# A change to a kernel

A Trainium2 kernel in raw Bass. Each change is traced through the code before it is run; then its result is given, and at the end why.

## The inputs

The reference program's inputs, by name, type and shape:

~~~text
L0_attn_a_x: float32 [4, 1024, 128]
L0_attn_a_Wq: float32 [128, 128]
L0_attn_a_Wk: float32 [128, 128]
L0_attn_a_Wv: float32 [128, 128]
L0_attn_a_Wo: float32 [128, 128]
L0_attn_b_Wq: float32 [128, 128]
L0_attn_b_bq: float32 [128]
L0_attn_b_Wk: float32 [128, 128]
L0_attn_b_bk: float32 [128]
L0_attn_b_Wv: float32 [128, 128]
L0_attn_b_bv: float32 [128]
L0_attn_b_Wa: float32 [16, 128]
L0_attn_b_ba: float32 [16]
L0_attn_b_Wb: float32 [16, 128]
L0_attn_b_bb: float32 [16]
L0_attn_b_conv_q: float32 [128, 1, 4]
L0_attn_b_conv_k: float32 [128, 1, 4]
L0_attn_b_conv_v: float32 [128, 1, 4]
L0_attn_b_Wo: float32 [128, 128]
L0_attn_b_bo: float32 [128]
L0_ffn_gate_w: float32 [128, 8]
L0_ffn_w1: float32 [8, 128, 256]
L0_ffn_w2: float32 [8, 256, 128]
L0_ffn_w3: float32 [8, 128, 256]
~~~

## The kernel

This version passes the check below. Parts that the changes do not touch are left out, as marked.

~~~python
from contextlib import ExitStack
import concourse.bass as bass
from concourse import mybir
F32 = mybir.dt.float32
BF16 = mybir.dt.bfloat16
ALU = mybir.AluOpType
ACT = mybir.ActivationFunctionType
AX = mybir.AxisListType
P = 128
H = 16
D = P // H
B = 4
S = 1024
N = B * S
NT = N // P
TB = S // P
CH = 512
NC_ = N // CH
CT = CH // P
LN_EPS = 1e-5
L2_EPS = 1e-6
NPART = 3
# ... lines 23 to 26 left out
GH = 4
# ... lines 28 to 32 left out
    def __init__(self, eng, sem, start=0):
        self.eng, self.sem, self.n = eng, sem, start
# ... lines 35 to 38 left out
def wait_used(eng, sem, value):
    if not (isinstance(value, int) and value <= 0):
        eng.wait_ge(sem, value)
def repeat(eng, n, body):
    body(0)
    with eng.Fori(1, n) as i:
        body(i)
# ... lines 46 to 53 left out
    def sb(self, name, shape, dt=F32):
        return self.ctx.enter_context(self.nc.sbuf_tensor(f"{self.phase}_{name}", shape, dt))
    def ps(self, name, shape, dt=F32):
        return self.ctx.enter_context(self.nc.psum_tensor(f"{self.phase}_{name}", shape, dt))
    def sem(self, name):
        s = self.ctx.enter_context(self.nc.semaphore(f"{self.phase}_{name}"))
        self.used.append(s)
        return s
    def sems(self, name, n):
        return [self.sem(f"{name}{i}") for i in range(n)]
# ... lines 64 to 78 left out
def load_and_turn_weights(nc, g, ins):
    with ExitStack() as ctx:
# ... lines 81 to 83 left out
        gates = m.sb("gates", [48, P])
# ... lines 85 to 90 left out
        s_small = m.sem("small_loaded")
        s_id0 = m.sem("ident_cleared")
        s_id = m.sem("ident_ready")
        s_sel = m.sem("selectors")
# ... lines 95 to 99 left out
        def _(sp):
# ... lines 101 to 103 left out
            sp.dma_start(gates[0:H, :], ins["b_Wa"]).then_inc(s_w, 16)
            sp.dma_start(gates[32:32 + H, :], ins["b_Wb"]).then_inc(s_w, 16)
            for i, n in enumerate(["b_bq", "b_bk", "b_bv"]):
                sp.dma_start(g.bias_qkv[:, i:i + 1], ins[n].rearrange("(c o) -> c o", o=1)).then_inc(s_small, 16)
            for i, n in enumerate(["b_conv_q", "b_conv_k", "b_conv_v"]):
# ... lines 109 to 117 stand in the diff
            for i in range(B):
                act.dma_start(g.x[:, i * TB:(i + 1) * TB, :], xd[:, i * TB:(i + 1) * TB, :]).then_inc(s_x[i], 16)
        @block.gpsimd
        def _(pool):
            pool.memset(gates[:, :], 0.0).then_inc(s_gates, 1)
            pool.memset(g.bias_ab[:, :], 0.0).then_inc(s_gates, 1)
            pool.memset(g.ident[:, :], 0.0).then_inc(s_id0, 1)
# ... lines 125 to 127 left out
            pool.affine_select(out=g.ident[:, :], in_=g.ident[:, :], compare_op=ALU.not_equal, fill=1.0,
                               base=0, pattern=[[-1, P]], channel_multiplier=1).then_inc(s_id, 1)
            for d in range(D):
                for i, w in enumerate([D / (D - 1), 1.0 / (D - 1)]):
                    v = g.varsel[:, i, 32 * i:32 * i + H]
                    pool.wait_ge(s_sel, 2 * d + i)
                    pool.affine_select(out=v, in_=v, compare_op=ALU.not_equal, fill=w, base=-H * d,
                                       pattern=[[-1, H]], channel_multiplier=1).then_inc(s_sel, 1)
# ... lines 136 to 209 left out
        rest = [m.sb(f"rest_{w}", [P, 2, CH]) for w in "qk"]
# ... lines 211 to 216 left out
        s_xn = m.sems("xn", 2)
# ... lines 218 to 232 left out
        s_out = m.sems("stored", 2)
        s_ones = m.sem("ones")
# ... lines 235 to 258 left out
            def body(i, last):
                for p in range(2):
                    if not (last and p == 1):
                        normalise(i + p, 1 - p)
                    wait_used(act, s_out[p], 16 * NDMA * i)
                    for w in range(2):
                        act.wait_ge(s_proj[w][p], i + 1)
                        wait_used(act, s_var[p], i)
                        act.activation(square[w][:, p, :], ps_qk[w][p][:, :], ACT.Square).then_inc(s_sq[w][p], 1)
                        act.activation(parts[w][:, p, 0, :], ps_qk[w][p][:, :], ACT.Copy).then_inc(s_p1[w][p], 1)
                    for w in range(2):
                        act.wait_ge(s_r[w][p], i + 1)
                        act.activation(parts[w][:, p, 1, :], rest[w][:, p, :], ACT.Copy).then_inc(s_p2[w][p], 1)
                    act.wait_ge(s_var[p], i + 1)
                    act.activation(vparts[:, p, 0, :], ps_var[0:48, :], ACT.Copy).then_inc(s_v1[p], 1)
                    act.wait_ge(s_vr[p], i + 1)
                    act.activation(vparts[:, p, 1, :], vrest[:, p, :], ACT.Copy).then_inc(s_v2[p], 1)
# ... lines 276 to 364 left out
EARLY = 2
def load_terms(sp, g, scr, b, s, i):
    heads, tok, row = slice(s * GH, (s + 1) * GH), slice(b * S, (b + 1) * S), i * NPART * K1
# ... lines 368 to 377 left out
STEPS = GH * TB
HALF = STEPS // 2
N_MAX = B * NQ * STEPS
STRIP = 32
# ... lines 382 to 574 left out
            def body(b, first, last):
                for s in range(NQ):
                    u = NQ * b + s
                    for j in range(2 * STEPS):
                        if j % STEPS == 2 * (HALF - LEAD + 3) and not (last and s == NQ - 1 and j >= STEPS):
                            take_max(2 * u + 1 + j // STEPS)
                        if j in (COPY_AT, COPY_AT + 2) and not (first and s == 0):
                            copy_acc(*prev(b, s), 1, (j - COPY_AT) // 2)
                        if j in (STEPS + COPY_AT, STEPS + COPY_AT + 2):
                            copy_acc(b, s, 0, (j - STEPS - COPY_AT) // 2)
                        act.wait_ge(s_prob, 2 * STEPS * u + j + 1)
                        if j % GH == 0 and not (first and s == 0 and j < PROBS):
                            act.wait_ge(s_pv, 4 * TB * u + 2 * ((j - PROBS) // GH + 1))
                        act.activation(probs[:, j % PROBS, :], ps_prob[:, j % 2, :], ACT.Exp).then_inc(s_exp, 1)
# ... lines 589 to 612 left out
            def body(b, first, last):
                for s in range(NQ):
                    for i in range(STEPS):
                        n = STEPS * (NQ * b + s) + i + HALF + LEAD
                        if n < N_MAX:
                            reduce_max(n)
                        if i == PV_LAG + 3 and not (first and s == 0):
                            normalise(*prev(b, s), 1)
                        if i == STEPS // 2 + PV_LAG + 3:
                            normalise(b, s, 0)
# ... lines 623 to 630 left out
        ps_y = [m.ps(f"ps_y{p}", [P, CH]) for p in range(2)]
# ... lines 632 to 724 left out
PAIRS = E * (E - 1) // 2
# ... lines 726 to 737 left out
    _, values = nc.values_load_multi_w_load_instructions(
        where, engines=[engine], min_val=0, max_val=max(NT * ROW, E * WE),
        skip_runtime_bounds_check_because="the plan is made of counts that the shapes bound")
# ... lines 741 to 746 left out
def moe(nc, g, ins, scr, phase, layer, norm_next, out=None):
# ... lines 748 to 769 left out
        at = m.sb("at", [P, NT, E])
# ... lines 771 to 773 left out
        both = m.sb("both", [P, NT, E])
# ... lines 775 to 780 left out
        base = m.sb("base", [P, PAIRS])
# ... lines 782 to 786 left out
        part = m.sb("part", [P, 2, NT, E])
# ... lines 788 to 818 left out
        ps_y = [m.ps(f"ps_y{i}", [P, CH]) for i in range(2)]
# ... lines 820 to 824 left out
        s_xn = m.sem("xn")
# ... lines 826 to 842 left out
        s_slot = m.sem("slots")
# ... lines 844 to 853 left out
        s_sum = m.sem("y_summed")
# ... lines 855 to 865 left out
        before, total = ps_p[:, 0:PAIRS], ps_p[:, PAIRS:2 * PAIRS]
# ... lines 867 to 1257 left out
def moe_layer(nc, g, ins, scr, phase, layer, norm_next, out=None):
    moe(nc, g, ins, scr, phase + "_moe", layer, norm_next, out)
# ... lines 1260 to 1266 stand in the diff
        UNITS = 3 * HB
# ... lines 1268 to 1281 stand in the diff
        s_xnT = m.sem("xnT")
        s_mm = m.sem("projected")
        s_got = m.sem("u")
        s_gmm = m.sem("gates")
        s_ab = m.sem("ab")
        s_about = m.sem("ab_stored")
        s_tap = m.sem("tap")
        s_y = m.sems("y", 3)
# ... lines 1290 to 1297 stand in the diff
            with eng.Fori(1, B - 1) as b:
                body(b, False)
            body(B - 1, True)
# ... lines 1301 to 1306 left out
        def _(pe):
# ... lines 1308 to 1320 left out
            def gates(b):
                for i in range(HB):
                    wait_used(pe, s_ab, HB * (b - 1) + i + 1)
# ... lines 1324 to 1343 stand in the diff
        def _(act):
            def normalise(b):
                for i in range(HB):
# ... lines 1347 to 1359 left out
            def gates(b):
                wait_used(act, s_about, 32 * b)
                for i in range(HB):
                    act.wait_ge(s_gmm, HB * b + i + 1)
                    act.activation(ab[:, i, :], ps_g[i][:, :], ACT.Identity, bias=g.bias_ab[:, :]).then_inc(s_ab, 1)
# ... lines 1365 to 1376 left out
            def body(b, last):
                if not last:
                    normalise(b + 1)
                gates(b)
                second_silu(b, 0)
                second_silu(b, 1)
                if not last:
                    first_silu(b + 1, 0)
                second_silu(b, 2)
                if not last:
                    first_silu(b + 1, 1)
                    first_silu(b + 1, 2)
            batches(act, body)
        @block.vector
        def _(dve):
# ... lines 1392 to 1396 left out
            def convolve(b, w):
# ... lines 1398 to 1400 left out
                by = g.conv[:, CHANNELS[w], :]
                taps.done(dve.tensor_scalar(y[:, w, :], u[:, w, 0:S], by[:, 0:1], None, ALU.mult))
                for j in range(1, K):
                    ins = dve.scalar_tensor_tensor(out=y[:, w, :], in0=u[:, w, j:j + S],
                                                   scalar=by[:, j:j + 1], in1=y[:, w, :],
                                                   op0=ALU.mult, op1=ALU.add)
# ... lines 1407 to 1426 stand in the diff
                sp.wait_ge(s_ab, HB * (b + 1))
                for i in range(2):
                    sp.dma_start(scr.ab[i][:, b * S:(b + 1) * S],
                                 ab[32 * i:32 * i + H, :, :].rearrange("h i t -> h (i t)")).then_inc(s_about, 16)
            def store_rows(b, w):
                sp.wait_ge(s_z[w], b + 1)
                sp.dma_start(scr.qkv[CHANNELS[w]][:, b * S:(b + 1) * S], z[:, w, :]).then_inc(s_out[w], 16)
            def load_gates(b):
                sp.wait_ge(s_about, 32 * (b + 1))
                for th, lane in lanes_of(b):
                    sp.dma_start(g.ab_lane[lane, :, :],
                                 scr.ab.rearrange("i h (b x t) -> x b h i t", b=B, x=2)[th, b]
                                 ).then_inc(g.s_ablane, 16)
            def load_rows(b, w, dst, sem):
# ... lines 1441 to 1457 stand in the diff
    return [(th, slice(P // 2 * th + H * b, P // 2 * th + H * (b + 1))) for th in range(2)]
L = 8
TH = S // 2
LB = TH // L
R = D // 2
W = P
WB = W // L
NW = S // W
COLS = D * LB
# ... lines 1467 to 1473 stand in the diff
        by_turn = lambda a: a[:, :].rearrange("p (t e c) -> p t e c", t=L, e=D)
        kt, Xwt, Xvt = by_turn(q), by_turn(k_chan), by_turn(a_chan)
        Xt = [Xwt, Xvt]
        Xw = m.sb("Xw", [P, TH, D])
        k_scale = m.sb("k_scale", [P, TH])
        to_end = m.sb("to_end", [P, TH])
# ... lines 1480 to 1485 left out
        weights = dec_and_windows[:, PAIRS_IN * LB:2 * PAIRS_IN * LB]
# ... lines 1487 to 1493 stand in the diff
        whole = m.sb("whole", [P, L, LB])
        bs = ab[:, 0, :].rearrange("p (t c) -> p t c", t=L)
        rest = ab[:, 1, :].rearrange("p (t c) -> p t c", t=L)
        end = m.sb("end", [P, LB])
        decay = m.sb("decay", [P, 2, WB])
        St = m.sb("state", [P, R, D])
        scan = slots[:, 0, :]
        XV_END = 2 * R * W
        P1_END = XV_END + 2 * R * L * (D + 1)
        P2_END = P1_END + R * D * (L + 1)
# ... lines 1504 to 1509 stand in the diff
        ps_X = [[m.ps(f"ps_X{w}{i}", [P, COLS]) for i in range(2)] for w in range(2)]
        ps_norm = ps_M[EARLY_M - 1][:, 0:P]
        s_norm = m.sem("norm")
        s_inv = m.sem("inverse_norm")
        s_turn = m.sem("norms_turned")
        s_rows = m.sem("norm_rows")
        s_nout = m.sem("norms_stored")
        s_ks = m.sem("k_scale_loaded")
        s_one = m.sem("ones")
        s_kt = m.sem("k_by_turn")
        s_vt = m.sem("v_by_turn")
        s_st = m.sem("scale_by_turn")
        s_rest = m.sem("rest_of_block")
        s_toend = m.sem("to_end_in_order")
        s_first = m.sem("first_unknowns")
        s_prod = m.sem("products")
        s_used = m.sem("products_summed")
        s_weighed = m.sem("M_weighed")
        s_solved = m.sems("X_solved", 2)
        s_scaled = m.sem("k_scaled")
        s_kout = m.sem("k_stored")
        s_chain = m.sem("chain")
        s_wready = m.sem("w_in_order")
        s_kready = m.sem("k_decayed")
        s_ready = m.sem("v_in_order")
        s_win = m.sems("window_loaded", 2)
        s_step = m.sems("step", 2)
        s_sig = m.sem("sigmoids")
        s_addend = m.sem("addend")
# ... lines 1539 to 1544 stand in the diff
        block = m.block()
        lanes = [(th, b, slice(HALF * th + H * b, HALF * th + H * (b + 1))) for th in range(2) for b in range(B)]
        NL = len(lanes)
        pieces, number = [], {}
# ... lines 1549 to 1553 left out
        def early(t):
            return min(t - 1, SLOT)
# ... lines 1556 to 1558 left out
        for t in range(1, L):
# ... lines 1560 to 1562 left out
            for w in range(2):
                add_piece(w, t, early(t), t)
            if t + EARLY_M < L:
                for j0, j1 in cuts(t + EARLY_M):
# ... lines 1567 to 1583 stand in the diff
                p = w % 2
                for r in range(2):
# ... lines 1586 to 1605 stand in the diff
                    sp.dma_start(kd[dst, p, :, :], k[src, :, tok]).then_inc(s_win[p], 16)
            def load_v(w):
# ... lines 1608 to 1628 stand in the diff
            store_u(NW - 2)
# ... lines 1630 to 1639 stand in the diff
            pe.transpose(ps_norm[0:NT, :], norm[:, 1, :], g.ident[:, :]).then_inc(s_turn, 1)
            def sum_M(n, t, j0, j1):
                if t == EARLY_M:
                    pe.wait_ge(s_rows, 1)
                wait_used(pe, s_weighed, t - EARLY_M)
# ... lines 1645 to 1649 left out
            def sum_X(n, w, t, j0, j1):
# ... lines 1651 to 1656 left out
                mm.then_inc(s_used, 1)
            for n, (kind, t, j0, j1) in enumerate(pieces):
                if kind == "M":
                    sum_M(n, t, j0, j1)
                else:
                    sum_X(n, kind, t, j0, j1)
        @block.vector
        def _(dve):
            norms = Count(dve, s_inv)
            dve.wait_ge(s_norm, 1)
# ... lines 1667 to 1670 left out
            dve.tensor_copy(norm_rows, ps_norm[0:NT, :]).then_inc(s_rows, 1)
            chain = Count(dve, s_chain)
            every = lambda a, n: a.unsqueeze(1).to_broadcast([P, n, TH])
# ... lines 1674 to 1692 left out
            def multiply_X(w, t, j0, j1):
                n = number[w, t, j0]
                wait_used(dve, s_solved[w], j1 - 1)
                wait_used(dve, s_used, n - SLOTS + 1)
                dve.tensor_tensor(slot_of(n, j0, j1), Xt[w][:, j0:j1, :, :],
                                  M_of(t, j0, j1).unsqueeze(2).to_broadcast([P, j1 - j0, D, LB]), ALU.mult
                                  ).then_inc(s_prod, 1)
            def subtract(w, t):
                dve.wait_ge(s_used, number[w, t, early(t)] + 1)
                dve.wait_ge(s_first, 2 * (t + 1))
                xt = Xt[w][:, t, :, :].rearrange("p e c -> p (e c)")
                dve.tensor_tensor(xt, xt, ps_X[w][t % 2][:, :], ALU.subtract).then_inc(s_solved[w], 1)
            def start_X(t):
                wide = lambda a: a[:, t:t + 1, :].to_broadcast([P, D, LB])
# ... lines 1707 to 1717 stand in the diff
            dve.wait_ge(s_chain, 2)
            for t in range(1, L):
                dve.tensor_tensor(whole[:, t, :], whole[:, t - 1, :], at[:, t, :], ALU.mult).then_inc(s_chain, 1)
                i = L - 1 - t
                dve.tensor_tensor(rest[:, i, :], rest[:, i + 1, :], at[:, i + 1, :], ALU.mult).then_inc(s_chain, 1)
                chain.n = chain.n + 2
                dve.wait_ge(s_chain, chain.n)
# ... lines 1725 to 1759 stand in the diff
                for p in range(2):
                    dve.wait_ge(s_win[p], 16 * LOADS * (i + 1))
                    for c in range(WB):
                        n = WB * (2 * i + p) + c
                        tok = slice(c * L, (c + 1) * L)
# ... lines 1765 to 1790 left out
        def _(act):
            def body(i):
                for p in range(2):
                    act.wait_ge(s_win[p], 16 * LOADS * (i + 1))
                    for c in range(WB):
                        n = WB * (2 * i + p) + c
                        if c == 0:
                            add_x(p, n, c)
                        wait_used(act, s_step[1], STEP * n)
                        if isinstance(n, int) and n == 0:
                            act.wait_ge(s_one, 1)
                        act.activation(p2[:, :, :, L], St[:, :, :], ACT.Copy, scale=decay[:, p, c:c + 1]
# ... lines 1803 to 1808 stand in the diff
                               ).then_inc(sem, 1)
            act.activation(norm[:, :, :], sumsq[:, :, :], ACT.Sqrt).then_inc(s_norm, 1)
            act.wait_ge(g.s_klane, 16 * NL)
            for t in range(EARLY_M):
                turn_lanes(kt, k, t, s_kt)
            act.wait_ge(g.s_ablane, 16 * NL)
            act.activation(at[:, :, :], in_turn(ab[:, 0, :]), ACT.Sigmoid).then_inc(s_sig, 1)
# ... lines 1816 to 1830 left out
            for t in range(L):
                for w, (dst, done) in enumerate(((Xw4, s_wready), (Xv4, s_ready))):
                    if t:
                        act.wait_ge(s_solved[w], t)
# ... lines 1835 to 1839 left out
            def add_x(p, n, c):
                wait_used(act, s_step[1], STEP * (n - 2) + 2)
# ... lines 1842 to 1856 stand in the diff
        xT = m.sb("xT", [P, S])
        ps_k = [m.ps(f"ps_k{p}", [P, S]) for p in range(2)]
# ... lines 1859 to 1869 stand in the diff
        s_qS = m.sem("qS")
# ... lines 1871 to 1881 left out
        def _(sp):
            for b in range(B):
                tok = slice(b * S, (b + 1) * S)
# ... lines 1885 to 1899 stand in the diff
                    pool.wait_ge(s_S, n + 1)
                    wait_used(pool, s_o, n - 1)
                    pool.tensor_tensor(qS[:, e % 2, :], q[:, b * S:(b + 1) * S], St[:, e % 2, :],
# ... lines 1903 to 1911 stand in the diff
                for i in range(2):
                    mm = pe.matmul(ps_k[e % 2][:, i * CH:(i + 1) * CH], spread[:, e, :],
                                   k[:, bass.ds(b * S + i * CH, CH)], start=True, stop=True)
                mm.then_inc(s_k, 1)
            def sum_o(b, e):
                n = D * b + e
                pe.wait_ge(s_qS, n + 1)
# ... lines 1919 to 1958 left out
            turn_x(B - 1)
# ... lines 1960 to 1981 stand in the diff
            def add(b):
                dve.wait_ge(s_y, b + 1)
                for t in range(TB):
# ... lines 1985 to 1990 left out
                for t in range(TB):
# ... lines 1992 to 1998 stand in the diff
                    dve.wait_ge(s_kd, n + 1)
                    wait_used(dve, s_qS, n - 1)
                    dve.tensor_tensor_scan(St[:, e % 2, :], a[:, tok], ps_k[e % 2][:, :], 0.0, ALU.mult,
                                           ALU.add).then_inc(s_S, 1)
                    if e == 3 and b:
                        add(b - 1)
# ... lines 2005 to 2013 stand in the diff
                for i in range(2):
                    ins = act.activation(oT[:, i * CH:(i + 1) * CH], ps_o[:, i * CH:(i + 1) * CH], ACT.Copy)
# ... lines 2016 to 2027 left out
def store(nc, out, x, name):
    with nc.semaphore(name) as s_out, nc.Block() as block:
# ... lines 2030 to 2033 left out
def build(nc, ins, out, stop=None):
    g, scr = Shared(), Shared()
    scr.terms_k = nc.dram_tensor("terms_k", (NPART, K1, H, N), BF16, kind="Internal").ap()
    scr.terms_q = nc.dram_tensor("terms_q", (NPART, N // CH, K1, H, CH), BF16, kind="Internal").ap()
    scr.qkv = [nc.dram_tensor(f"delta_{w}", (P, N), F32, kind="Internal").ap() for w in "qkv"]
    scr.ab = nc.dram_tensor("delta_ab", (2, H, N), F32, kind="Internal").ap()
    scr.k_scale = nc.dram_tensor("delta_k_scale", (N,), F32, kind="Internal").ap()
    scr.k = nc.dram_tensor("delta_k_normed", (P, N), F32, kind="Internal").ap()
    scr.xg = nc.dram_tensor("expert_rows", (N, ROW), F32, kind="Internal").ap()
    scr.xd = nc.dram_tensor("rows_and_out", (N, P), F32, kind="Internal").ap()
    scr.u = nc.dram_tensor("delta_u", (P, N), F32, kind="Internal").ap()
    with ExitStack() as ctx:
        m = Mem(nc, ctx, "all")
        g.x = m.sb("x", [P, NT, P])
        g.ident = m.sb("ident", [P, P])
        g.ones = m.sb("ones", [P, P])
        g.varsel = m.sb("varsel", [P, 2, 48])
        g.wT = m.sb("wT", [P, 8, P])
        g.gatesT = m.sb("gatesT", [P, 48])
# ... lines 2053 to 2059 stand in the diff
        g.s_load = m.sems("terms_loaded", NQ)
        g.s_scat = m.sem("rows_scattered")
# ... lines 2062 to 2067 stand in the diff
        g.stats = m.sb("stats", [P, NT, 6])
        g.rstd = m.sb("rstd", [P, NT])
# ... lines 2070 to 2090 left out
        with ExitStack() as bctx:
            mb = Mem(nc, bctx, "b")
            q_scale = mb.sb("q_scale", [P, NT])
            sumsq = mb.sb("sumsq", [P, 2, NT])
            g.k_lane = mb.sb("k_lane", [P, D, TH])
# ... lines 2096 to 2107 stand in the diff
_INS = ["a_x", "a_Wq", "a_Wk", "a_Wv", "a_Wo", "b_Wq", "b_bq", "b_Wk", "b_bk", "b_Wv", "b_bv", "b_Wa", "b_ba",
        "b_Wb", "b_bb", "b_conv_q", "b_conv_k", "b_conv_v", "b_Wo", "b_bo", "f_gate_w", "f_w1", "f_w2", "f_w3"]
# ... lines 2110 to 2115 left out
    arrays, ins = {}, {}
# ... lines 2117 to 2119 left out
        ins[name] = nc.dram_tensor(f"in_{name}", a.shape, mybir.dt.from_np(a.dtype), kind="ExternalInput").ap()
# ... lines 2121 to 2124 left out
~~~

## The check

Each version is built for the chip and then run in the instruction-level simulator with its race detector on. The run must end, and the outputs must be finite and agree with the reference within bounds. A version can fail by a data race, a semaphore race, a deadlock, NaN or inf, wrong values, a read of memory that it has not written, or a refusal by the build. The simulator fills memory that was never written with NaN and refuses most reads of bytes that still belong to an earlier tile.

## Change 1, to the kernel above

~~~diff
--- before.py
+++ after.py
@@ -109,9 +109,8 @@
                 sp.dma_start(g.conv[:, i, :], ins[n].rearrange("c o k -> c (o k)")).then_inc(s_small, 16)
             sp.dma_start(g.bias_ab[0:H, :], ins["b_ba"].rearrange("(c o) -> c o", o=1)).then_inc(s_small, 16)
             sp.dma_start(g.bias_ab[32:32 + H, :], ins["b_bb"].rearrange("(c o) -> c o", o=1)).then_inc(s_small, 16)
-            sp.dma_start(g.bo_row[:, :], ins["b_bo"].rearrange("(o c) -> o c", o=1)).then_inc(s_small, 16)
             sp.dma_start(g.gate_w[:, :], ins["f_gate_w"]).then_inc(s_small, 16)
-            sp.wait_ge(s_small, 16 * 10)
+            sp.wait_ge(s_small, 16 * 9)
         @block.scalar
         def _(act):
             xd = ins["a_x"].rearrange("b (t p) c -> p (b t) c", p=P)
@@ -1260,7 +1259,7 @@
 K = 4
 LEFT = K // 2
 CHANNELS = (1, 0, 2)
-def project_conv(nc, g, scr, sumsq):
+def project_conv(nc, g, ins, scr, sumsq):
     with ExitStack() as ctx:
         m = Mem(nc, ctx, "conv")
         HB = S // CH
@@ -1268,14 +1267,15 @@
         xn = m.sb("xn", [P, HB, CT, P])
         xnT = m.sb("xnT", [P, HB, CH])
         ab = m.sb("ab", [48, HB, CH])
+        bo = m.sb("bo", [P, P])
         u = m.sb("u", [P, 3, LEFT + S + K - 1 - LEFT])
         y = m.sb("y", [P, 3, S])
+        sq = m.sb("sq", [P, 2, S])
         z = m.sb("z", [P, 3, S])
-        sq = m.sb("sq", [P, 2, S])
         ps_x = [m.ps(f"ps_x{i}", [P, CH]) for i in range(HB)]
         ps = [m.ps(f"ps{i}", [P, CH]) for i in range(3)]
         ps_g = [m.ps(f"ps_g{i}", [48, CH]) for i in range(HB)]
-        ps_s = m.ps("ps_s", [P, 2, TB])
+        ps_s = m.ps("ps_s", [P, 2, NT])
         s_pad = m.sem("padded")
         s_xn = m.sems("xn", HB)
         s_turn = m.sems("turned", HB)
@@ -1290,8 +1290,8 @@
         s_z = m.sems("z", 3)
         s_sq = m.sems("squared", 2)
         s_sum = m.sem("summed")
-        s_ss = m.sem("sums_out")
-        s_out = m.sems("stored", 3)
+        s_bias = m.sem("bias_loaded")
+        s_out = g.s_rows_out
         block = m.block()
         def batches(eng, body):
             body(0, False)
@@ -1324,20 +1324,20 @@
                     pe.matmul(ps_g[i][:, :], g.gatesT[:, :], xnT[:, i, :], start=True, stop=True
                               ).then_inc(s_gmm, 1)
             def sums(b):
-                wait_used(pe, s_ss, b)
                 for w in range(2):
                     pe.wait_ge(s_sq[w], b + 1)
                     for t in range(TB):
-                        mm = pe.matmul(ps_s[:, CHANNELS[w], t:t + 1], sq[:, w, t * P:(t + 1) * P], g.ones[:, 0:1],
+                        mm = pe.matmul(ps_s[:, CHANNELS[w], bass.ds(b * TB + t, 1)], sq[:, w, t * P:(t + 1) * P], g.ones[:, 0:1],
                                        start=True, stop=True)
                 mm.then_inc(s_sum, 1)
             turn(0)
             project(0)
+            gates(0)
             def body(b, last):
-                gates(b)
                 if not last:
                     turn(b + 1)
                     project(b + 1)
+                    gates(b + 1)
                 sums(b)
             batches(pe, body)
         @block.scalar
@@ -1407,20 +1407,24 @@
                     if j < K - 1:
                         taps.done(ins)
                 ins.then_inc(s_y[w], 1)
-            def take_sums(b):
-                dve.wait_ge(s_sum, b + 1)
-                dve.tensor_copy(sumsq[:, :, bass.ds(b * TB, TB)], ps_s[:, :, :]).then_inc(s_ss, 1)
+            def add_bias():
+                dve.wait_ge(s_bias, 16)
+                for i in range(HB):
+                    dve.wait_ge(s_xn[i], B)
+                dve.tensor_tensor(g.x[:, :, :], g.x[:, :, :], bo[:, :].unsqueeze(1).to_broadcast([P, NT, P]), ALU.add)
+            def take_sums():
+                dve.wait_ge(s_sum, B)
+                dve.tensor_copy(sumsq[:, :, :], ps_s[:, :, :])
             take_turned(0)
             def body(b, last):
                 convolve(b, 0)
                 convolve(b, 1)
                 if not last:
                     take_turned(b + 1)
-                if not (isinstance(b, int) and b == 0):
-                    take_sums(b - 1)
                 convolve(b, 2)
             batches(dve, body)
-            take_sums(B - 1)
+            add_bias()
+            take_sums()
         @block.sync
         def _(sp):
             def store_gates(b):
@@ -1441,17 +1445,16 @@
                 sp.wait_ge(s_out[w], 16 * (b + 1))
                 for th, lane in lanes_of(b):
                     sp.dma_start(dst[lane, :, :], of_half(scr.qkv[CHANNELS[w]], th, b)).then_inc(sem, 16)
+            sp.dma_start(bo[:, :], ins["b_bo"].rearrange("(o c) -> o c", o=1).to_broadcast([P, P])).then_inc(s_bias, 16)
             for b in range(B):
                 if b:
                     load_rows(b - 1, 2, g.v_lane, g.s_vlane)
                 store_gates(b)
                 store_rows(b, 0)
+                load_gates(b)
+                load_rows(b, 0, g.k_lane, g.s_klane)
                 store_rows(b, 1)
-                load_rows(b, 0, g.k_lane, g.s_klane)
                 store_rows(b, 2)
-                load_gates(b)
-            sp.wait_ge(s_out[1], 16 * B)
-            sp.wait_ge(s_out[2], 16 * B)
 def of_half(a, th, b):
     return a.rearrange("(h d) (b x t) -> x b h d t", h=H, b=B, x=2)[th, b]
 def lanes_of(b):
@@ -1467,7 +1470,13 @@
 SLOTS = 3
 SLOT = 4
 EARLY_M = 4
-def solve_and_scan(nc, g, scr, sumsq, q_scale, q, k_chan, a_chan):
+def selectors_in(slots):
+    spread = slots[:, 1, 0:D * P].rearrange("p (e c) -> p e c", e=D)
+    gather = slots[:, 1, D * P:2 * D * P].rearrange("p (e h d) -> p e h d", e=D, h=H)
+    same = slots[:, 2, 0:P].rearrange("p (h d) -> p h d", h=H)
+    rowsel = slots[:, 2, P:P + D]
+    return spread, gather, same, rowsel
+def solve_and_scan(nc, g, scr, sumsq, q_scale, q, k_chan, a_chan, slots):
     with ExitStack() as ctx:
         m = Mem(nc, ctx, "solve")
         k, Xv, ab = g.k_lane, g.v_lane, g.ab_lane
@@ -1487,7 +1496,6 @@
         weight_of = lambda t: weights[:, first(t):first(t) + t * LB]
         M = m.sb("M", [P, PAIRS_IN * LB])
         M_of = lambda t, j0, j1: M[:, first(t) + j0 * LB:first(t) + j1 * LB].rearrange("p (j c) -> p j c", c=LB)
-        slots = m.sb("slots", [P, SLOTS, SLOT * COLS])
         at = m.sb("a_by_turn", [P, L, LB])
         bt = m.sb("b_by_turn", [P, L, LB])
         st = m.sb("s_by_turn", [P, L, LB])
@@ -1504,6 +1512,7 @@
         xv = scan[:, 0:XV_END].rearrange("p (p2 r t) -> p p2 r t", p2=2, r=R)
         p1 = scan[:, XV_END:P1_END].rearrange("p (p2 r t e) -> p p2 r t e", p2=2, r=R, t=L)
         p2 = scan[:, P1_END:P2_END].rearrange("p (r e t) -> p r e t", r=R, e=D)
+        spread, gather, same, rowsel = selectors_in(slots)
         norm = sumsq
         norm_rows = m.sb("norm_rows", [NT, P])[:, :]
         ps_M = [m.ps(f"ps_M{i}", [P, COLS]) for i in range(EARLY_M)]
@@ -1539,6 +1548,9 @@
         s_decayed = m.sem("decayed")
         s_uout = m.sems("u_stored", 2)
         s_chan = m.sem("channels_loaded")
+        s_achan = m.sem("decays_loaded")
+        s_same = m.sem("same_head")
+        s_rowsel = m.sem("row_of_head")
         HALF = P // 2
         LOADS = 2 * 4
         STEP = 4
@@ -1567,17 +1579,24 @@
                     add_piece("M", t + EARLY_M, j0, j1)
         def slot_of(n, j0, j1):
             return slots[:, n % SLOTS, 0:(j1 - j0) * COLS].rearrange("p (j e c) -> p j e c", e=D, c=LB)
+        def u_rows(w, dh, b):
+            tok = slice(b * S + w * W, b * S + (w + 1) * W)
+            return scr.u[:, tok].rearrange("(h d) t -> h d t", h=H)[:, dh * R:(dh + 1) * R, :]
+        def u_lanes(w, dh, b):
+            return xv[HALF * dh + H * b:HALF * dh + H * (b + 1), w % 2, :, :]
         @block.sync
         def _(sp):
+            sp.wait_ge(s_rows, 1)
+            sp.dma_start(scr.k_scale.rearrange("(t p) -> t p", p=P), norm_rows).then_inc(s_nout, 16)
+            for w in range(1, 3):
+                sp.wait_ge(g.s_rows_out[w], 16 * B)
             for th, lane in lanes_of(B - 1):
                 sp.dma_start(Xv[lane, :, :], of_half(scr.qkv[2], th, B - 1)).then_inc(g.s_vlane, 16)
-            sp.wait_ge(s_rows, 1)
-            sp.dma_start(scr.k_scale.rearrange("(t p) -> t p", p=P), norm_rows).then_inc(s_nout, 16)
             sp.wait_ge(s_nout, 16)
             for th, b, lane in lanes:
                 sp.dma_start(k_scale[lane, :], scr.k_scale.rearrange("(b x t) -> x b t", b=B, x=2)[th, b]
                              .unsqueeze(0).to_broadcast([H, TH])).then_inc(s_ks, 16)
-            sp.wait_ge(s_scaled, 1)
+            sp.wait_ge(s_scaled, 4)
             for th, b, lane in lanes:
                 sp.dma_start(of_half(scr.k, th, b), k[lane, :, :]).then_inc(s_kout, 16)
             def store_u(w):
@@ -1586,20 +1605,22 @@
                     sp.wait_ge(s_step[r], STEP * WB * (w + 1))
                 for dh in range(2):
                     for b in range(B):
-                        lane = slice(HALF * dh + H * b, HALF * dh + H * (b + 1))
-                        tok = slice(b * S + w * W, b * S + (w + 1) * W)
-                        sp.dma_start(scr.u[:, tok].rearrange("(h d) t -> h d t", h=H)[:, dh * R:(dh + 1) * R, :],
-                                     xv[lane, p, :, :]).then_inc(s_uout[p], 16)
+                        if (w, dh) == (NW - 1, 1):
+                            continue
+                        sp.dma_start(u_rows(w, dh, b), u_lanes(w, dh, b)).then_inc(s_uout[p], 16)
             def window(w):
                 p, t0 = w % 2, w * W % TH
                 src = slice(HALF * (w * W // TH), HALF * (w * W // TH + 1))
                 tok, blocks = slice(t0, t0 + W), slice(t0 // L, t0 // L + WB)
                 return p, src, tok, blocks, [slice(0, HALF), slice(HALF, P)]
+            def load_decay(w):
+                p, src, tok, blocks, both = window(w)
+                for dst in both:
+                    sp.dma_start(decay[dst, p, :], end[src, blocks]).then_inc(s_win[p], 16)
             def load_w(w):
                 p, src, tok, blocks, both = window(w)
                 for dst in both:
                     sp.dma_start(xw[dst, p, :, :], Xw[src, tok, :]).then_inc(s_win[p], 16)
-                    sp.dma_start(decay[dst, p, :], end[src, blocks]).then_inc(s_win[p], 16)
             def load_k(w):
                 p, src, tok, blocks, both = window(w)
                 for dst in both:
@@ -1608,21 +1629,25 @@
                 p, src, tok, blocks, both = window(w)
                 for dh, dst in enumerate(both):
                     sp.dma_start(xv[dst, p, :, :], Xv[src, dh * R:(dh + 1) * R, tok]).then_inc(s_win[p], 16)
+            sp.wait_ge(s_rest, 1)
+            for w in range(2):
+                load_decay(w)
+            sp.wait_ge(s_kready, 4)
+            load_k(0)
             sp.wait_ge(s_wready, 1)
-            for w in range(2):
-                load_w(w)
-            sp.wait_ge(s_kready, 1)
-            for w in range(2):
-                load_k(w)
+            load_w(0)
             sp.wait_ge(s_ready, 1)
-            for w in range(2):
-                load_v(w)
-            sp.dma_start(a_chan[:, :], scr.ab[0].unsqueeze(1).to_broadcast([H, D, N])).then_inc(s_chan, 16)
+            load_v(0)
+            load_k(1)
+            load_w(1)
+            load_v(1)
+            sp.dma_start(a_chan[:, :], scr.ab[0].unsqueeze(1).to_broadcast([H, D, N])).then_inc(s_achan, 16)
             sp.dma_start(q[:, :], scr.qkv[0]).then_inc(s_chan, 16)
             sp.dma_start(k_chan[:, :], scr.k).then_inc(s_chan, 16)
             for w in range(2, NW):
                 store_u(w - 2)
                 sp.wait_ge(s_uout[w % 2], 16 * 2 * B * (w // 2))
+                load_decay(w)
                 load_w(w)
                 load_k(w)
                 load_v(w)
@@ -1630,10 +1655,20 @@
             store_u(NW - 1)
             for p in range(2):
                 sp.wait_ge(s_uout[p], 16 * 2 * B * (NW // 2))
-            sp.wait_ge(s_chan, 48)
+            sp.wait_ge(s_chan, 32)
         @block.gpsimd
         def _(pool):
             pool.memset(St[:, :, :], 0.0).then_inc(s_one, 1)
+            pool.wait_ge(s_used, len(pieces))
+            pool.memset(same[:, :, :], 1.0).then_inc(s_same, 1)
+            pool.wait_ge(s_same, 1)
+            pool.affine_select(out=same[:, :, :], in_=same[:, :, :], compare_op=ALU.is_ge, fill=0.0, base=0,
+                               pattern=[[-D, H], [0, D]], channel_multiplier=1).then_inc(s_same, 1)
+            pool.wait_ge(s_same, 2)
+            pool.affine_select(out=same[:, :, :], in_=same[:, :, :], compare_op=ALU.is_ge, fill=0.0, base=D - 1,
+                               pattern=[[D, H], [0, D]], channel_multiplier=-1).then_inc(s_same, 1)
+            pool.wait_ge(s_same, 3)
+            pool.memset(gather[:, :, :, :], 0.0).then_inc(s_same, 1)
         @block.tensor
         def _(pe):
             pe.wait_ge(s_inv, 2)
@@ -1707,11 +1742,21 @@
                 dve.tensor_tensor(Xwt[:, t, :, :], kt[:, t, :, :], wide(whole), ALU.mult).then_inc(s_first, 1)
                 dve.wait_ge(s_vt, t + 1)
                 dve.tensor_tensor(Xvt[:, t, :, :], Xvt[:, t, :, :], wide(bt), ALU.mult).then_inc(s_first, 1)
-            def in_order(by):
-                return dve.tensor_tensor(k[:, :, :], k[:, :, :], every(by, D), ALU.mult)
+            def quarter(by, i):
+                rows = slice(i * D // 4, (i + 1) * D // 4)
+                return dve.tensor_tensor(k[:, rows, :], k[:, rows, :], every(by, D // 4), ALU.mult)
+            def scale_k(i):
+                dve.wait_ge(s_ks, 16 * NL)
+                dve.wait_ge(s_kt, L)
+                quarter(k_scale[:, :], i).then_inc(s_scaled, 1)
+            def decay_k(i):
+                dve.wait_ge(s_toend, 1)
+                dve.wait_ge(s_kout, 16 * NL)
+                dve.wait_ge(s_scaled, 4)
+                quarter(to_end[:, :], i).then_inc(s_kready, 1)
             for t in range(1, EARLY_M):
                 multiply_M(t)
-            dve.wait_ge(s_sig, 2)
+            dve.wait_ge(s_sig, 1)
             dve.tensor_copy(whole[:, 0, :], at[:, 0, :]).then_inc(s_chain, 1)
             dve.memset(rest[:, L - 1, :], 1.0).then_inc(s_chain, 1)
             chain.n = 2
@@ -1725,35 +1770,41 @@
             dve.tensor_copy(end[:, :], whole[:, L - 1, :]).then_inc(s_rest, 1)
             multiply_M(EARLY_M)
             dve.wait_ge(s_st, 1)
+            dve.wait_ge(s_sig, 2)
             chain.done(dve.tensor_tensor(bs, bt[:, :, :], st[:, :, :], ALU.mult))
             dve.wait_ge(s_rest, 1)
             chain.done(dve.scalar_tensor_tensor(out=whole[:, :, :], in0=whole[:, :, :], scalar=-1.0, in1=bs,
                                                 op0=ALU.mult, op1=ALU.mult))
+            for w in range(1, 3):
+                dve.wait_ge(g.s_rows_out[w], 16 * B)
             start_X(0)
             dve.wait_ge(s_first, 2)
             for t in range(1, L):
                 weigh_M(t)
                 if early(t):
-                    for w in range(2):
-                        multiply_X(w, t, 0, early(t))
+                    multiply_X(0, t, 0, early(t))
+                    if t == 2:
+                        scale_k(0)
+                    multiply_X(1, t, 0, early(t))
                 if t > 1:
                     for w in range(2):
                         subtract(w, t - 1)
-                for w in range(2):
-                    multiply_X(w, t, early(t), t)
+                multiply_X(0, t, early(t), t)
+                if 2 <= t <= 4:
+                    scale_k(t - 1)
+                if t == L - 1:
+                    decay_k(0)
+                multiply_X(1, t, early(t), t)
                 start_X(t)
                 if t + EARLY_M < L:
                     multiply_M(t + EARLY_M)
-                if t == L - 4:
-                    dve.wait_ge(s_ks, 16 * NL)
-                    in_order(k_scale[:, :]).then_inc(s_scaled, 1)
-                if t == L - 2:
-                    dve.wait_ge(s_toend, 1)
-                    dve.wait_ge(s_kout, 16 * NL)
-                    dve.wait_ge(s_scaled, 1)
-                    in_order(to_end[:, :]).then_inc(s_kready, 1)
-            for w in range(2):
-                subtract(w, L - 1)
+            decay_k(1)
+            decay_k(2)
+            subtract(0, L - 1)
+            decay_k(3)
+            subtract(1, L - 1)
+            dve.tensor_reduce(rowsel[:, :], g.ident[:, :].rearrange("p (h e) -> p e h", h=H), AX.X,
+                              ALU.add).then_inc(s_rowsel, 1)
             dve.wait_ge(s_one, 1)
             def body(i):
                 halves = [slice(r * R // 2, (r + 1) * R // 2) for r in range(2)]
@@ -1803,6 +1854,18 @@
                                        ).then_inc(s_decayed, 1)
                         if c + 1 < WB:
                             add_x(p, n + 1, c + 1)
+                        if isinstance(n, int) and n < 2 * WB and c % 2:
+                            prepare_out(p, c // 2)
+            def prepare_out(p, e):
+                if p == 0:
+                    act.wait_ge(s_same, 4)
+                    act.wait_ge(s_rowsel, 1)
+                    act.activation(spread[:, e, :], same.rearrange("p h d -> p (h d)"), ACT.Copy, scale=rowsel[:, e:e + 1])
+                    act.activation(gather[:, e, :, e], same[:, :, e], ACT.Copy)
+                else:
+                    act.wait_ge(s_achan, 16)
+                    piece = slice(e * CH, (e + 1) * CH)
+                    act.activation(a_chan[:, piece], a_chan[:, piece], ACT.Sigmoid)
             in_turn = lambda a: a.rearrange("p (c t) -> p t c", t=L)
             def turn_lanes(dst, lane, t, sem):
                 act.activation(dst[:, t, :, :], lane[:, :, :].rearrange("p e (c t) -> p t e c", t=L)[:, t], ACT.Copy
@@ -1842,15 +1905,16 @@
                 act.activation(p1[:, c % 2, :, :, D], xv[:, p, :, c * L:(c + 1) * L], ACT.Copy
                                ).then_inc(s_addend, 1)
             repeat(act, NW // 2, body)
-def delta_out(nc, g, scr, q_scale, q, k, a):
+            w = NW - 1
+            for r in range(2):
+                act.wait_ge(s_step[r], STEP * WB * (w + 1))
+            for b in range(B):
+                act.dma_start(u_rows(w, 1, b), u_lanes(w, 1, b)).then_inc(s_uout[w % 2], 16)
+def delta_out(nc, g, scr, q_scale, q, k, a, slots):
     with ExitStack() as ctx:
         m = Mem(nc, ctx, "out")
         u = m.sb("u", [P, N])
-        same = m.sb("same", [P, H, D])
-        rowsel = m.sb("rowsel", [P, D])
-        spread = m.sb("spread", [P, D, P])
-        gather = m.sb("gather", [P, D, H, D])
-        bo = m.sb("bo", [P, P])
+        spread, gather, _, _ = selectors_in(slots)
         St = m.sb("St", [P, 2, S])
         qS = m.sb("qS", [P, 2, S])
         oT = m.sb("oT", [P, S])
@@ -1859,11 +1923,6 @@
         ps_o = m.ps("ps_o", [P, S])
         ps_y = [m.ps(f"ps_y{i}", [P, CT, P]) for i in range(2)]
         s_in = m.sems("loaded", 4)
-        s_same = m.sem("same")
-        s_sel = m.sem("selectors")
-        s_bo = m.sem("bo")
-        s_a = m.sem("a_sigmoids")
-        s_bias = m.sem("bias_added")
         s_k = m.sem("k_spread")
         s_kd = m.sem("kd")
         s_S = m.sem("S")
@@ -1885,15 +1944,6 @@
                 sp.dma_start(u[:, tok], scr.u[:, tok]).then_inc(s_in[b], 16)
         @block.gpsimd
         def _(pool):
-            pool.memset(same[:, :, :], 1.0).then_inc(s_same, 1)
-            pool.wait_ge(s_same, 1)
-            pool.affine_select(out=same[:, :, :], in_=same[:, :, :], compare_op=ALU.is_ge, fill=0.0, base=0,
-                               pattern=[[-D, H], [0, D]], channel_multiplier=1).then_inc(s_same, 1)
-            pool.wait_ge(s_same, 2)
-            pool.affine_select(out=same[:, :, :], in_=same[:, :, :], compare_op=ALU.is_ge, fill=0.0, base=D - 1,
-                               pattern=[[D, H], [0, D]], channel_multiplier=-1).then_inc(s_same, 1)
-            pool.wait_ge(s_same, 3)
-            pool.memset(gather[:, :, :, :], 0.0).then_inc(s_same, 1)
             for b in range(B):
                 for e in range(D):
                     n = D * b + e
@@ -1903,9 +1953,6 @@
                                        ALU.mult).then_inc(s_qS, 1)
         @block.tensor
         def _(pe):
-            pe.matmul(ps_y[0][:, 0, :], g.ones[0:1, :], g.bo_row[:, :], start=True, stop=True).then_inc(s_bo, 1)
-            pe.wait_ge(s_sel, 2 * D + 1)
-            pe.wait_ge(s_bias, 1)
             def spread_k(b, e):
                 n = D * b + e
                 wait_used(pe, s_S, n - 1)
@@ -1960,22 +2007,9 @@
             route(B - 1)
         @block.vector
         def _(dve):
-            dve.wait_ge(s_bo, 1)
-            dve.tensor_copy(bo[:, :], ps_y[0][:, 0, :]).then_inc(s_bias, 1)
-            dve.wait_ge(s_bias, 1)
-            dve.tensor_tensor(g.x[:, :, :], g.x[:, :, :], bo[:, :].unsqueeze(1).to_broadcast([P, NT, P]), ALU.add)
-            dve.wait_ge(s_same, 4)
-            dve.tensor_reduce(rowsel[:, :], g.ident[:, :].rearrange("p (h e) -> p e h", h=H), AX.X,
-                              ALU.add).then_inc(s_sel, 1)
-            dve.wait_ge(s_sel, 1)
-            for e in range(D):
-                dve.tensor_scalar(spread[:, e, :], same[:, :, :].rearrange("p h d -> p (h d)"),
-                                  rowsel[:, e:e + 1], None, ALU.mult).then_inc(s_sel, 1)
-                dve.tensor_copy(gather[:, e, :, e], same[:, :, e]).then_inc(s_sel, 1)
-            for b in range(B):
-                dve.wait_ge(s_in[b], 16)
             def spread_u(b, e):
                 n = D * b + e
+                dve.wait_ge(s_in[b], 16)
                 dve.wait_ge(s_k, n + 1)
                 dve.tensor_tensor(ps_k[e % 2][:, :], u[:, b * S:(b + 1) * S], ps_k[e % 2][:, :],
                                   ALU.mult).then_inc(s_kd, 1)
@@ -1992,7 +2026,6 @@
                     bn_stats_of(nc, g, b * TB + t)
             for b in range(B):
                 tok = slice(b * S, (b + 1) * S)
-                dve.wait_ge(s_a, b + 1)
                 for e in range(D):
                     n = D * b + e
                     spread_u(b, e)
@@ -2005,9 +2038,6 @@
             add(B - 1)
         @block.scalar
         def _(act):
-            for b in range(B):
-                tok = slice(b * S, (b + 1) * S)
-                act.activation(a[:, tok], a[:, tok], ACT.Sigmoid).then_inc(s_a, 1)
             for b in range(B):
                 act.wait_ge(s_o, D * (b + 1))
                 wait_used(act, s_y, b)
@@ -2053,7 +2083,6 @@
         g.bias_qkv = m.sb("bias_qkv", [P, 3])
         g.conv = m.sb("conv", [P, 3, K])
         g.bias_ab = m.sb("bias_ab", [48, 1])
-        g.bo_row = m.sb("bo_row", [1, P])
         g.gate_w = m.sb("gate_w", [P, E])
         g.w_all = m.sb("w_all", [P, E, 3 * F])
         g.s_experts = m.sem("experts_loaded")
@@ -2062,6 +2091,7 @@
         g.s_klane = m.sem("k_lanes_loaded")
         g.s_vlane = m.sem("v_lanes_loaded")
         g.s_ablane = m.sem("gate_lanes_loaded")
+        g.s_rows_out = m.sems("channel_rows_stored", 3)
         g.s_back = m.sem("rows_added")
         g.gate_c = m.sb("gate_c", [P, E])
         g.raw = g.wT[:, 0:2, :].rearrange("p w (t e) -> p (w t) e", e=E)
@@ -2096,12 +2126,13 @@
             g.v_lane = mb.sb("v_lane", [P, D, TH])
             g.ab_lane = mb.sb("ab_lane", [P, 2, TH])
             layer_norm_scales(nc, g, "ln_b")
-            project_conv(nc, g, scr, sumsq)
+            project_conv(nc, g, ins, scr, sumsq)
+            slots = mb.sb("slots", [P, SLOTS, SLOT * COLS])
             q = mb.sb("q", [P, N])
             k = mb.sb("k", [P, N])
             a = mb.sb("a", [P, N])
-            solve_and_scan(nc, g, scr, sumsq, q_scale, q, k, a)
-            delta_out(nc, g, scr, q_scale, q, k, a)
+            solve_and_scan(nc, g, scr, sumsq, q_scale, q, k, a, slots)
+            delta_out(nc, g, scr, q_scale, q, k, a, slots)
         if stop == "x3":
             return store(nc, out, g.x, "dbg")
         moe_layer(nc, g, ins, scr, "moe2", 1, False, out)
~~~

### Trace

1. Hunks in order.
 - Weights: the `bo_row` load goes; `s_small` wait becomes 9.
 - `project_conv`: takes `ins`; adds `bo` and `s_bias`; `sq` and `z` swap; `ps_s` becomes [P,2,NT]; `s_ss` goes; `s_out` is `g.s_rows_out`.
 - PE: `gates` runs one batch ahead; `sums` writes column `b * TB + t`.
 - DVE: `add_bias` on `g.x`; one `take_sums`.
 - SP in conv: `bo` load, loads reordered, end waits gone.
 - Solve: `slots` comes from outside; selector views in slots 1 and 2; `s_achan`, `s_same`, `s_rowsel`; `s_scaled` and `s_kready` count to 4; window loads reordered; `s_sig` wait split; last `u` rows partly on ACT; `prepare_out`.
 - `delta_out`: selector and bias setup removed.
 - `build`: `g.s_rows_out` and `slots` made.

2. `s_small`: 3 biases, 3 conv weights, 2 gate biases and 1 `gate_w` make 9 DMAs, 144. The wait is `16 * 9`.

3. PSUM in conv: `ps_x` 2, `ps` 3, `ps_g` 2 and `ps_s` 1 give 8 banks; `ps_s` is 2*32*4 = 256 bytes. Each sum is a single `start=True` matmul into its own column, so clearing the bank's bits loses no partial sum, as the Trainium skill's PSUM page says only bits are cleared. All 64 columns are written before DVE reads at `s_sum >= B`; no read overlaps a write.

4. Does the early `gates` deadlock? `gates(0)` has values -1 and 0, both skipped. In body(0), `gates(1)` waits `s_ab` 1 and 2, which ACT's `gates(0)` posts after `s_gmm` 1 and 2 from the PE prologue. At b=2, `gates(3)` waits 5 and 6 from ACT's `gates(2)`. No cycle appears.

5. Does `add_bias` race with the normalise reads of `g.x`? It waits `s_xn[i] >= B`. The incrementing lines are left out; with one increment per half and batch, 4 is the last. `bo` is ordered by `s_bias`. `ins` inside `convolve` is local there, so SP sees the parameter.

6. Do in-flight stores still read freed `z`? Conv offsets: `xn` 0, `xnT` 4096, `ab` 8192, `bo` 12288, `u` 12800, `y` about 25124, `sq` about 37412, `z` about 45604 to 57892. The new tiles there are `slots` 0 to 24576, `q` to 40960, `k` to 57344, `a` to 73728. `z[:,0]` is finished by `load_rows(b, 0, ...)`. `z[:,1]` and `z[:,2]` lie under `k` and the head of `a`. `Xwt` is first written by `start_X(0)`, after DVE's `dve.wait_ge(g.s_rows_out[w], 16 * B)`. `Xvt` needs the last v lanes, which SP loads after the same waits; the ACT wait on those lanes is among the left-out lines. The printed DVE wait closes the `k` part.

7. Selector space: `slots` rows hold 2048 elements. `spread` and `gather` take 1024 each of slot 1; `same` takes 128 and `rowsel` 8 of slot 2; `scan` ends at 1888 of slot 0. GpSimd waits `s_used` for `len(pieces)`, so PE has read every slot. DVE writes `rowsel` after `subtract(1, L - 1)`, whose wait is for the last piece. `s_same` runs 1, 2, 3, 4, and ACT waits 4 and `s_rowsel` 1.

8. `prepare_out`: in `body(0)`, odd c gives e = 0..7 for both p, so all 8 selector slices and all 8 pieces of 512 columns of `a_chan` are covered. `s_achan` comes from a DMA queued after `load_v(1)`, which does not depend on the scan, so ACT cannot block it.

9. Counts: `s_win` gets 2 decay, 2 w, 2 k and 2 v = 8 = `LOADS`. `s_uout[1]` gets 28 stores from SP and 4 from ACT, 32*16 = 512, as SP waits. `s_chan` gets 32. `s_scaled` and `s_kready` each reach 4 (t=2 gives quarters 0 and 1, t=3 and 4 the rest; decay quarters 0 to 3). `load_k(0)` follows `decay_k(3)`, behind the last `weigh_M` on DVE. The layout of the window tile is left out.

10. The split `s_sig` wait: does anything before the new second wait depend on the second sigmoid? ACT's first is
 `act.activation(at[:, :, :], in_turn(ab[:, 0, :]), ACT.Sigmoid).then_inc(s_sig, 1)`.
 The second follows among left-out lines. It must supply `s_sig` 2 and `bt`, whose source is the other gate, `ab[:, 1, :]`.
 DVE now does `dve.wait_ge(s_sig, 1)`, copies `at` into `whole`, and runs
 `dve.memset(rest[:, L - 1, :], 1.0)`.
 The context line says `rest = ab[:, 1, :].rearrange("p (t c) -> p t c", t=L)`.
 So `rest` is not separate memory: row 7 is columns 448 to 511 of `ab[:, 1, :]`.

11. Is this write ordered otherwise? At value 1 only the `ab[:, 0, :]` sigmoid is complete. The old wait for 2 held DVE until the second read had finished. `dve.wait_ge(s_sig, 2)` now stands before `bs`, after the whole chain: for t=1, `rest[:, 6, :]` writes columns 384 to 447; for t=7, `rest[:, 0, :]` writes 0 to 63. The whole of `ab[:, 1, :]` is overwritten before that wait. `s_chan` waits are DVE on itself. `multiply_M` for t=1..3 concerns k and cannot follow the later ACT read. `dve.wait_ge(s_st, 1)` also comes after the chain. No printed line orders the ACT read before the DVE writes. The overview page of the Trainium skill says engines run in parallel and synchronise only through semaphores.

12. `delta_out`: `spread` and `gather` were finished by ACT in the preceding block; `a` was sigmoided there; `s_in[b]` is now waited in `spread_u`. The removed `s_bias`, `s_sel` and `s_a` waits guarded only work that moved.

13. Ranking: the one fault is write against read on `ab[:, 1, :]`, DVE `memset` and `rest` products against the second ACT sigmoid. It is unordered on every schedule, so the race detector should report it, ahead of any wrong beta reaching the output. Only the left-out position of the second sigmoid adds doubt, and it increments after the first. The forecast is a data race.

Verdict before the run: it fails with a data race (chance of passing: 6 in 100).

### Result

The version failed with a data race.

~~~text
RaceCondition: Single-core race (core 0)
WRITE(b_ab_lane) without proper synchronization with prior op READ(b_ab_lane) which is Activation instruction #1546, but this WRITE is only synchronized with Activation instructions through #1545.
Prior Instruction I-27857 : ACT Activation out=[dt.float32@solve_b_by_turn_set:[[512, 128], [1, 512]]] in=[dt.float32@b_ab_lane_set+512:[[1024, 128], [1, 8], [8, 64]], 0, 1, 0] func=ActivationFunctionType.Sigmoid  update:S[solve_sigmoids]++1
Current Instruction I-26068 : DVE Memset out=[dt.float32@b_ab_lane_set+960:[[1024, 128], [1, 64]]] mode=Const constant=1065353216  update:S[solve_chain]++1
~~~

## Trying a fix

Steps 10 and 11 found this. The prior READ, `b_ab_lane_set+512`, is the second sigmoid, Activation #1546, posting `solve_sigmoids`. The WRITE at +960 is the DVE memset of `rest` row 7 (512 + 448), synchronized only through #1545. The second wait belongs directly before that memset.

~~~diff
--- before.py
+++ after.py
@@ -1759,4 +1759,5 @@
             dve.wait_ge(s_sig, 1)
             dve.tensor_copy(whole[:, 0, :], at[:, 0, :]).then_inc(s_chain, 1)
+            dve.wait_ge(s_sig, 2)
             dve.memset(rest[:, L - 1, :], 1.0).then_inc(s_chain, 1)
             chain.n = 2
@@ -1771,5 +1772,4 @@
             multiply_M(EARLY_M)
             dve.wait_ge(s_st, 1)
-            dve.wait_ge(s_sig, 2)
             chain.done(dve.tensor_tensor(bs, bt[:, :, :], st[:, :, :], ALU.mult))
             dve.wait_ge(s_rest, 1)
~~~

DVE now holds the memset and every later `rest` product until `s_sig` is 2, so both sigmoids have read `ab_lane`; the copy of `at` still needs only 1. The wait also covers `bt` for `bs`. The kernel before the change waited for 2 one line earlier, so no new deadlock is expected. The main risk is a second race hidden by this one, in the reordered window loads, the selectors or the reused `z` memory. Chance of passing: 77 in 100.

The patched version passed the check.

The pass bears out the cause; the patched version was not run on a chip. The patch cures the fault: each DVE write to `rest` now follows both sigmoids. It gives up the overlap of the `rest` and `whole` product chain with the second sigmoid, and keeps only the first copy into `whole` ahead of the wait. The hidden second race that the forecast feared did not show. No run tested the change's other hunks alone.

## Why change 1 failed

The deciding rule comes from the Trainium skill's overview page: engines run in parallel, are ordered only through semaphores, and unsynced access to one memory is a real hazard. A write through a view that reuses an input's bytes must therefore be ordered after another engine's read of those bytes.

Before the change the same memset was protected by `dve.wait_ge(s_sig, 2)`, which stood ahead of the copy into `whole`. On a chip the sigmoid could read ones or partial products in place of gate values (not run).

The trace in hindsight. The forecast of the trace was right. Step 10 decided it, by seeing that `rest` lies in `ab[:, 1, :]`; step 11 found no wait in between. The doubt of steps 10 and 13, where the left-out second sigmoid stands and what it reads, is settled by the message, and the patched version passes with the wait ahead of the memset.

False in step 11: "`s_chan` waits are DVE on itself". The chain waits are on `s_chain`; `s_chan` counts SP's channel loads. Also in step 11, the remark that `multiply_M` "cannot follow the later ACT read" rested on left-out lines. Step 5's count for `s_xn` did too.

To carry over. When a wait on a counting semaphore is split so that work starts at a lower value, list which reads and writes the higher value also covered. Check each access now ahead of the later wait: a write, also one through a view, against the bytes of those reads, and a read or a write against the bytes of those writes. A clash matters where nothing else orders the two.
